# A change to a kernel

A Trainium2 kernel in Tile for eight cores. Each change is traced through the code before it is run; then its result is given, and at the end why.

## The inputs

From the reference program:

~~~python
kernel_name = 'mk_decoder_postln_d1_seqx_r8_0bb897'
~~~

The reference program's inputs, by name, type and shape, before any split over the cores:

~~~text
x: bfloat16 [8, 256, 128]
ctx_1024: bfloat16 [8, 1601, 128]
L0_attn_Wq: bfloat16 [128, 128]
L0_attn_Wk: bfloat16 [128, 128]
L0_attn_Wv: bfloat16 [128, 128]
L0_attn_Wp: bfloat16 [128, 128]
L0_attn_pos_emb_k: bfloat16 [256, 8]
L0_xattn_Wq: bfloat16 [128, 128]
L0_xattn_Wk: bfloat16 [128, 128]
L0_xattn_Wv: bfloat16 [128, 128]
L0_xattn_Wo: bfloat16 [128, 128]
L0_ffn_Wr: bfloat16 [128, 8]
L0_ffn_W1: bfloat16 [8, 128, 512]
L0_ffn_W2: bfloat16 [8, 512, 128]
~~~

## The kernel

This version passes the check below.

~~~python
from concourse import mybir
import concourse.bass as bass
from concourse.libnrt import PhysicalAddress, get_dma_mask_from_physical, logical_to_physical_core_id
BF = mybir.dt.bfloat16
F32 = mybir.dt.float32
F16 = mybir.dt.float16
U32 = mybir.dt.uint32
AF = mybir.ActivationFunctionType
OP = mybir.AluOpType
AX = mybir.AxisListType
PSUM = bass.MemoryType.PSUM
END = object()
GROUP = [list(range(8))]
C = 128
NCH = 2
NB = C // 16
NKT = 13
PREP = (1, 1, 2, 0, 1, 0, 1, 0, 1, 0, 1, 0, 0, 0, 0, 1, 1, 1, 1)
NEXT = (0, 0, 0, 0, 0, 0, 0, 0, 0, 0, 1, 0, 1, 1, 1, 1, 1, 1, 1, 1, 1, 1)
EARLY = 3
SC = 1.0 / (8.0 ** 0.5)
_DBG = False
def input_shard_spec():
    s = ("core_a", "core_b", "hbm")
    return {"x": (s, None, None), "ctx_1024": (s, None, None)}
def kernel(tc, ins, outs):
    nc = tc.nc
    with tc.tile_pool(name="cp", bufs=1) as cp, tc.tile_pool(
        name="wp", bufs=2
    ) as wp, tc.tile_pool(
        name="big", bufs=3, space=PSUM
    ) as pbig, tc.tile_pool(name="ms", bufs=1, space=PSUM) as pms, tc.tile_pool(
        name="ac", bufs=1, space=PSUM
    ) as pac:
        with tc.manual_schedule(engines={mybir.EngineType.PE}):
            _body(tc, nc, ins, outs, cp, wp, pbig, pms, pac)
def _body(tc, nc, ins, outs, cp, wp, pbig, pms, pac):
    V, S, G, T = nc.vector, nc.scalar, nc.gpsimd, nc.tensor
    def dump(name, ap):
        if _DBG:
            d = nc.dram_tensor("dbg_" + name, list(ap.shape), ap.dtype)
            nc.sync.dma_start(out=d[:], in_=ap)
    def load(eng, n, src, shape):
        t = cp.tile(shape, BF, name=n)
        eng.dma_start(out=t[:], in_=src)
        return t
    x_tok = load(nc.sync, "x_tok", ins["x"][0].rearrange("(c p) d -> p c d", p=C), [C, NCH, 128])
    wq = load(nc.scalar, "wq", ins["L0_attn_Wq"][:, :], [128, 128])
    wk = load(nc.sync, "wk", ins["L0_attn_Wk"][:, :], [128, 128])
    posn = load(nc.scalar, "posn", ins["L0_attn_pos_emb_k"].rearrange("(t p) d -> p t d", p=128), [128, 2, 8])
    wv = load(nc.sync, "wv", ins["L0_attn_Wv"][:, :], [128, 128])
    ctx = cp.tile([128, NKT, 128], BF, name="ctx")
    cin = ins["ctx_1024"][0]
    nc.sync.dma_start(out=ctx[:, 0:12, :], in_=cin[0:1536, :].rearrange("(p k) d -> p k d", p=128))
    xk = load(nc.scalar, "xk", ins["L0_xattn_Wk"][:, :], [128, 128])
    nc.sync.dma_start(out=ctx[0:65, 12, :], in_=cin[1536:1601, :])
    xv = load(nc.sync, "xv", ins["L0_xattn_Wv"][:, :], [128, 128])
    wr = load(nc.sync, "wr", ins["L0_ffn_Wr"][:, :], [128, 8])
    warm = cp.tile([128, 512], BF, name="warm")
    V.memset(warm[:], 0.0)
    tab = cp.tile([1, 8], F32, name="tab")
    S.activation(tab[:], warm[0:1, 0:8], AF.Exp)
    pwm = pac.tile([128, 512], F32, name="pwm", tag="acc")
    def spin(n):
        for _ in range(n):
            T.matmul(pwm[:], warm[:, 0:128], warm[:], start=True, stop=True)
    idb = cp.tile([128, 128], BF, name="idb")
    idf = cp.tile([128, 128], F32, name="idf")
    idh = cp.tile([128, 128], F16, name="idh")
    G.memset(idf[:], 1.0)
    G.affine_select(out=idf[:], in_=idf[:], pattern=[[-1, 128]], compare_op=OP.is_equal, fill=0.0, base=0, channel_multiplier=1)
    V.tensor_copy(idb[:], idf[:])
    r4 = cp.tile([8, 4, 32], BF, name="r4")
    G.memset(r4[:], 1.0)
    G.affine_select(out=r4[:], in_=r4[:], pattern=[[-8, 4], [1, 32]], compare_op=OP.is_equal, fill=0.0, base=0, channel_multiplier=-1)
    mj = cp.tile([128, 16], F32, name="mj")
    G.memset(mj[:], SC)
    G.affine_select(out=mj[:], in_=mj[:], pattern=[[8, 16]], compare_op=OP.is_ge, fill=0.0, base=-120, channel_multiplier=1)
    G.affine_select(out=mj[:], in_=mj[:], pattern=[[-8, 16]], compare_op=OP.is_ge, fill=0.0, base=127, channel_multiplier=-1)
    m16 = cp.tile([128, 16], F32, name="m16")
    G.memset(m16[:], 1.0)
    G.affine_select(out=m16[:], in_=m16[:], pattern=[[-8, 16]], compare_op=OP.is_ge, fill=0.0, base=0, channel_multiplier=1)
    G.affine_select(out=m16[:], in_=m16[:], pattern=[[8, 16]], compare_op=OP.is_ge, fill=0.0, base=7, channel_multiplier=-1)
    mh = cp.tile([128, 8, 16], BF, name="mh")
    V.tensor_tensor(out=mh[:], in0=m16[:, 0:8].unsqueeze(2).broadcast_to([128, 8, 16]), in1=m16[:, 8:16].unsqueeze(2).broadcast_to([128, 8, 16]), op=OP.add)
    WqS = cp.tile([128, 4, 4, 8, 4], BF, name="WqS")
    xq = load(nc.gpsimd, "xq", ins["L0_xattn_Wq"][:, :], [128, 128])
    wp_ = load(nc.gpsimd, "wp_", ins["L0_attn_Wp"][:, :], [128, 128])
    xo = load(nc.gpsimd, "xo", ins["L0_xattn_Wo"][:, :], [128, 128])
    vs = cp.tile([128, 2, 16, 32], BF, name="vs")
    G.memset(vs[:], 0.0)
    G.memset(vs[:, :, :, 16:17], 1.0)
    v2 = cp.tile([128, NKT, 16, 32], BF, name="v2")
    G.memset(v2[:, 0:5], 0.0)
    G.memset(WqS[:], 0.0)
    G.memset(v2[:, 5:NKT], 0.0)
    G.memset(v2[:, :, :, 16:17], 1.0)
    epsc = cp.tile([C, 1], F32, name="epsc")
    G.memset(epsc[:], -0.5)
    spin(4)
    xT = cp.tile([128, 256], BF, name="xT")
    px = pms.tile([128, 256], BF, name="px", tag="ms")
    for c in range(NCH):
        T.transpose(px[:, c * C:(c + 1) * C], x_tok[:, c, :], idb[:])
    V.tensor_copy(xT[:], px[:])
    pw = pbig.tile([128, 3, 128], BF, name="pw", tag="big")
    T.transpose(pw[:, 0, :], wq[:], idb[:])
    WqT = cp.tile([128, 128], BF, name="WqT")
    V.tensor_copy(WqT[:], pw[:, 0, :])
    wqR = cp.tile([128, 16, 16, 8], BF, name="wqR")
    for g in range(2):
        V.tensor_copy(wqR[:, g * 8:g * 8 + 8], WqT[:, g * 64:g * 64 + 64].rearrange("p (h d) -> p h d", d=8).unsqueeze(2).broadcast_to([128, 8, 16, 8]))
    eT = cp.tile([8, 512], BF, name="eT")
    ptx = cp.tile([128, 496], BF, name="ptx")
    kh = cp.tile([128, 256], BF, name="kh")
    kl = cp.tile([128, 256], BF, name="kl")
    WkT = cp.tile([128, 128], BF, name="WkT")
    WvT = cp.tile([128, 128], BF, name="WvT")
    V.tensor_copy(idh[:], idf[:])
    def prefix():
        T.transpose(pw[:, 1, :], wk[:], idb[:])
        S.copy(WkT[:], pw[:, 1, :])
        pet = pac.tile([8, 256], BF, name="pet", tag="acc")
        for t in range(2):
            T.transpose(pet[:, t * 128:(t + 1) * 128], posn[:, t, :], idb[:])
        for o, n, i0 in ((127, 128, 128), (255, 128, 0), (0, 127, -128), (383, 128, -127)):
            src = pet[:, i0:i0 + n] if i0 >= 0 else pet[:, -i0:1 - i0].broadcast_to([8, n])
            S.activation(eT[:, o:o + n], src, AF.Copy, scale=2.0)
        pk = pms.tile([128, 256], F32, name="pk", tag="ms")
        T.matmul(pk[:], WkT[:], xT[:], start=True, stop=True)
        S.copy(kh[:], pk[:])
        V.tensor_tensor(out=kl[:], in0=pk[:], in1=kh[:], op=OP.subtract)
        yield
        pp = pac.tile([128, 496], F32, name="pp", tag="acc")
        for k in range(4):
            for g in range(4):
                jr = 4 * g + k
                T.matmul(pp[32 * g:32 * g + 32, :], r4[:, k, :], eT[:, jr:jr + 496], start=(k == 0), stop=(k == 3), skip_group_check=True, tile_position=(0, 32 * g))
        S.copy(ptx[:], pp[:])
        yield
    def late_consts():
        negm = cp.tile([128, 1], F32, name="negm")
        V.tensor_reduce(out=negm[:], in_=idf[:, 1:128:4], axis=AX.X, op=OP.add, negate=True)
        tri = cp.tile([C, C], BF, name="tri")
        G.memset(tri[:], 1.0)
        G.affine_select(out=tri[:], in_=tri[:], pattern=[[1, C]], compare_op=OP.is_ge, fill=0.0, base=0, channel_multiplier=-1)
        ones = cp.tile([C, C], BF, name="ones")
        G.memset(ones[:], 1.0)
        iot = cp.tile([C, 8], F32, name="iot")
        G.iota(iot[:], pattern=[[1, 8]], base=0, channel_multiplier=0, allow_small_or_imprecise_dtypes=True)
        rlt = cp.tile([8, 8, 8], F32, name="rlt")
        G.memset(rlt[:], 1.0)
        G.affine_select(out=rlt[:], in_=rlt[:], pattern=[[1, 8], [-1, 8]], compare_op=OP.is_gt, fill=0.0, base=0, channel_multiplier=0)
        pid = G.partition_id()
        before = cp.tile([8, 8], F32, name="before")
        G.tensor_copy(before[:], rlt[:].rearrange("a p r -> a (p r)")[:, bass.ds(pid * 8, 8)])
        return negm, tri, ones, iot, before
    negm, tri, ones, iot, before = late_consts()
    WF = cp.tile([128, 2, 128], F32, name="WF")
    wrF = cp.tile([128, 8], F32, name="wrF")
    ctxT = cp.tile([128, NKT * 128], BF, name="ctxT")
    NK = 1536 + 65
    kS = cp.tile([128, 4, NK], BF, name="kS")
    onek = cp.tile([32, NK], BF, name="onek")
    G.memset(onek[:], 1.0)
    kT = [cp.tile([128, 1024], BF, name="kTa"), cp.tile([128, NK - 1024], BF, name="kTb")]
    XkT = cp.tile([128, 128], BF, name="XkT")
    XvT = cp.tile([128, 128], BF, name="XvT")
    XqT = cp.tile([128, 128], BF, name="XqT")
    km = cp.tile([128, 4], F32, name="km")
    w12 = []
    def prep():
        pw = pac.tile([128, 6, 128], BF, name="pw2", tag="acc")
        T.transpose(pw[:, 0, :], xk[:], idb[:])
        T.transpose(pw[:, 1, :], xv[:], idb[:])
        T.transpose(pw[:, 5, :], wv[:], idb[:])
        S.copy(XkT[:], pw[:, 0, :])
        pc = pbig.tile([128, 1024], BF, name="pc", tag="big")
        for kt in range(8):
            T.transpose(pc[:, kt * 128:kt * 128 + 128], ctx[:, kt, :], idb[:])
        S.copy(ctxT[:, 0:1024], pc[:])
        yield
        pc = pms.tile([128, NK - 1024], BF, name="pc1", tag="ms")
        for kt in range(8, NKT):
            m = 128 if kt < 12 else 65
            T.transpose(pc[:, (kt % 8) * 128:(kt % 8) * 128 + m], ctx[0:m, kt, :], idb[0:m, 0:m])
        S.copy(ctxT[:, 1024:NK], pc[:])
        S.copy(XvT[:], pw[:, 1, :])
        S.copy(WvT[:], pw[:, 5, :])
        yield
        for half in range(2):
            o, n = (0, 1024) if half == 0 else (1024, NK - 1024)
            pq = pbig.tile([128, 1024], F32, name="pq", tag="big")
            for a in range(0, n, 512):
                b = min(n, a + 512)
                T.matmul(pq[:, a:b], XkT[:], ctxT[:, o + a:o + b], start=True, stop=True)
            S.copy(kT[half][:], pq[:, 0:n])
            for c in range(4):
                for t in range(2):
                    (nc.sync if t else nc.gpsimd).dma_start(out=kS[t:128:4, c, o:o + n], in_=kT[half][32 * c:32 * c + 32, :])
            yield
        for t in range(2, 4):
            nc.sync.dma_start(out=kS[t:128:4, :, :], in_=onek[:].unsqueeze(1).broadcast_to([32, 4, NK]))
        w12.append(load(nc.sync, "w1", ins["L0_ffn_W1"].rearrange("e d f -> d e f"), [128, 8, 512]))
        w12.append(load(nc.sync, "w2", ins["L0_ffn_W2"].rearrange("e (t f) d -> f e t d", f=128), [128, 8, 4, 128]))
        pv = pms.tile([128, 2, 128], F32, name="pv", tag="ms")
        for t in range(2):
            T.matmul(pv[:, t, :], xT[:, t * 128:(t + 1) * 128], WvT[:], start=True, stop=True)
        pvr = pv[:].rearrange("p t (h d) -> p t h d", d=8)
        V.tensor_copy(vs[:, :, :, 0:8], pvr)
        V.tensor_tensor(out=vs[:, :, :, 8:16], in0=pvr, in1=vs[:, :, :, 0:8], op=OP.subtract)
        yield
        T.transpose(pw[:, 2, :], xq[:], idb[:])
        T.transpose(pw[:, 3, :], wp_[:], idb[:])
        T.transpose(pw[:, 4, :], xo[:], idb[:])
        for u in range(2):
            S.copy(WqS[:, :, :, :, u], pw[:, 2, :].rearrange("p (c r d) -> p c r d", c=4, d=8))
        S.copy(XqT[:], pw[:, 2, :])
        S.copy(WF[:], pw[:, 3:5, :])
        G.tensor_copy(wrF[:], wr[:])
        yield
        for k0 in range(0, NKT, 4):
            nk = min(4, NKT - k0)
            m = 128 if nk == 4 else 65
            pq = pac.tile([128, 4, 128], F32, name="pqv", tag="acc")
            for k in range(nk):
                T.matmul(pq[0:m, k, :], ctxT[:, (k0 + k) * 128:(k0 + k) * 128 + m], XvT[:], start=True, stop=True)
            part = (kT[0][:, 0:512], kT[0][:, 512:1024], kT[1][:], km[:, 0:3])[k0 // 4]
            V.tensor_reduce(out=km[:, k0 // 4:k0 // 4 + 1], in_=part, axis=AX.X, op=OP.max, apply_absolute_value=True)
            S.copy(v2[0:m, k0:k0 + nk, :, 0:8], pq[0:m, 0:nk, :].rearrange("p k (h d) -> p k h d", d=8))
            yield
    unsafe = [cp.tile([1, 1], mybir.dt.int32, name=f"unsafe_{i}") for i in range(NCH)]
    accs = [None] * NCH
    crossing = []
    x1 = [cp.tile([C, 128], F32, name=f"x1_{i}") for i in range(NCH)]
    qS = [cp.tile([128, 4, C], BF, name=f"qS_{i}") for i in range(NCH)]
    x2 = [cp.tile([C, 128], F32, name=f"x2_{i}") for i in range(NCH)]
    oh = cp.tile([C, NCH, 8], BF, name="oh")
    ohf = cp.tile([C, NCH, 8], F32, name="ohf")
    x22 = [cp.tile([C, 128], F32, name=f"x22_{i}") for i in range(NCH)]
    ohT = cp.tile([8, NCH, C], F32, name="ohT")
    lim = cp.tile([C, NCH], F32, name="lim")
    fo = [cp.tile([C, 128], F32, name=f"fo_{i}") for i in range(NCH)]
    call = cp.tile([8, 8, 1], F32, name="call")
    land = cp.tile([C, NCH, 8, 128], BF, name="land")
    mine = [cp.tile([C, 128], BF, name=f"mine_{i}") for i in range(NCH)]
    G.memset(land[:], 0.0)
    def layernorm(dst, src):
        st = wp.tile([C, 6], F32, name="bnst")
        mv = wp.tile([C, 2], F32, name="bnmv")
        rs = wp.tile([C, 1], F32, name="bnrs")
        V.bn_stats(out=st[:], in_=src)
        V.bn_aggr(out=mv[:], in_=st[:])
        V.tensor_scalar(out=rs[:], in0=mv[:, 1:2], scalar1=1e-5, scalar2=None, op0=OP.add)
        G.tensor_tensor(out=rs[:], in0=rs[:], in1=epsc[:], op=OP.pow)
        V.tensor_scalar(out=dst, in0=src, scalar1=mv[:, 0:1], scalar2=rs[:], op0=OP.subtract, op1=OP.mult)
    def attn_out(pa, k, res, dst, sp=0):
        ac = wp.tile([128, 4, C], F32, name=f"ac{k}")
        V.tensor_copy(ac[:], pa[:])
        hot(2 * sp)
        yield
        pt = pms.tile([C, 4, 128], F32, name="pd", tag="ms")
        for c in range(4):
            T.transpose(pt[:, c, :], ac[:, c, :], idf[:])
        hot(2 * sp)
        pv = pt[:].rearrange("p c (r i) -> p c r i", i=32)
        rd = wp.tile([C, 4, 4], F32, name=f"rd{k}")
        V.reciprocal(out=rd[:], in_=pv[:, :, :, 16])
        rb = rd[:].unsqueeze(3).broadcast_to([C, 4, 4, 8])
        y = wp.tile([C, 4, 4, 8], F32, name=f"y{k}")
        if k == 0:
            V.tensor_reduce(out=y[:], in_=pv[:, :, :, 0:16].rearrange("p c r (u d) -> p c r d u", u=2), axis=AX.X, op=OP.add)
            V.tensor_tensor(out=y[:], in0=y[:], in1=rb, op=OP.mult)
        else:
            V.tensor_tensor(out=y[:], in0=pv[:, :, :, 0:8], in1=rb, op=OP.mult)
        yield
        pyt = pms.tile([128, C], F32, name="pyt", tag="ms")
        T.transpose(pyt[:], y[:].rearrange("p c r d -> p (c r d)"), idf[:])
        yT = wp.tile([128, C], F32, name=f"yT{k}")
        V.tensor_copy(yT[:], pyt[:])
        hot(sp)
        yield
        pr = pms.tile([C, 128], F32, name="pr", tag="ms")
        T.matmul(pr[:], yT[:], WF[:, k, :], start=True, stop=True)
        hot(5 * sp)
        xr = wp.tile([C, 128], F32, name=f"xr{k}")
        V.tensor_tensor(out=xr[:], in0=pr[:], in1=res, op=OP.add)
        layernorm(dst, xr[:])
    def self_chunk(i):
        cs = slice(i * C, (i + 1) * C)
        HB = NB // 2
        qb = [wp.tile([128, HB, 16, 16], F16, name=f"qb{z}") for z in range(2)]
        qm = [wp.tile([128, 2, HB, 8, 16], BF, name=f"qm{z}") for z in range(2)]
        pq = pms.tile([128, C], F32, name="pqs", tag="ms")
        T.matmul(pq[:], WqT[:], xT[:, cs], start=True, stop=True)
        qh = wp.tile([128, C], BF, name="qh")
        ql = wp.tile([128, C], BF, name="ql")
        V.tensor_scalar(out=qh[:], in0=pq[:], scalar1=SC, scalar2=None, op0=OP.mult)
        V.scalar_tensor_tensor(out=ql[:], in0=pq[:], scalar=SC, in1=qh[:], op0=OP.mult, op1=OP.subtract)
        def mask_q(z):
            for u, q in enumerate((qh, ql)):
                (G if i else V).tensor_tensor(
                    out=qm[z][:, u],
                    in0=q[:, z * 64:z * 64 + 64].rearrange("p (b j) -> p b j", j=16).unsqueeze(2).broadcast_to([128, HB, 8, 16]),
                    in1=mh[:].unsqueeze(1).broadcast_to([128, HB, 8, 16]),
                    op=OP.mult,
                )
        def mask_qb(z, h0, n, src):
            V.tensor_tensor(
                out=qb[z][:, :, h0:h0 + n, :].rearrange("p b h j -> p h b j"),
                in0=src[:, :, z * 64:z * 64 + 64].rearrange("p h (b j) -> p h b j", j=16),
                in1=mj[:].unsqueeze(1).unsqueeze(1).broadcast_to([128, n, HB, 16]),
                op=OP.mult,
            )
        mask_q(0)
        yield
        for g in range(2):
            pqb = pbig.tile([128, 8, C], F32, name="pqb", tag="big")
            for h in range(8):
                T.matmul(pqb[:, h, :], wqR[:, g * 8 + h].rearrange("p j d -> p (j d)"), xT[:, cs], start=True, stop=True)
            for z in range(2):
                mask_qb(z, g * 8, 8, pqb)
            yield
        mask_q(1)
        et = wp.tile([128, 2, 16, C], F16, name="et")
        def flip(u, e):
            pt = (pms if i == 0 or crossing else pbig).tile([128, 2, 2, 2, 128], F16, name="pt", tag="ms" if i == 0 or crossing else "big")
            for t in range(2):
                for b2 in range(2):
                    for hh in range(2):
                        T.transpose(pt[:, t, b2, hh, :], e[:, hh, b2, t * 128:(t + 1) * 128], idh[:])
            ev = et[:].rearrange("p t h (b j) -> p t b h j", j=16)
            for t in range(2):
                V.tensor_copy(ev[:, t, u * 2:u * 2 + 2], pt[:, t].rearrange("p b g (h j) -> p b (g h) j", j=16))
        prev = None
        for u in range(NB // 2):
            pbt = pbig.tile([128, 2, 2, 256], F32, name="pb0", tag="big")
            pb = [pbt[:, 0], pbt[:, 1]]
            for b2 in range(2):
                b = u * 2 + b2
                s0 = i * C + b * 16
                for hh in range(2):
                    T.matmul(pb[hh][:, b2, :], qb[b // HB][:, b % HB, hh * 8:hh * 8 + 8, :].rearrange("p h j -> p (h j)"), ptx[:, 240 - s0:496 - s0], start=(b2 == 0), stop=False, skip_group_check=True)
            yield
            for b2 in range(2):
                b = u * 2 + b2
                for k, (qi, kk) in enumerate(((0, kh), (1, kh), (0, kl))):
                    for hh in range(2):
                        p = slice(hh * 64, hh * 64 + 64)
                        T.matmul(pb[hh][:, b2, :], qm[b // HB][p, qi, b % HB].rearrange("p h j -> p (h j)"), kk[p, :], start=False, stop=(k == 2), skip_group_check=True)
            e = wp.tile([128, 2, 2, 256], F16, name="e")
            mx = [wp.tile([128, 2], F32, name=f"mx{hh}") for hh in range(2)]
            for hh in range(2):
                V.tensor_reduce(out=mx[hh][:], in_=pb[hh], axis=AX.X, op=OP.max, negate=True)
            for hh in range(2):
                for b2 in range(2):
                    S.activation(e[:, hh, b2, :], pb[hh][:, b2, :], AF.Exp, bias=mx[hh][:, b2:b2 + 1])
            yield
            if prev is not None:
                flip(*prev)
                yield
            prev = (u, e)
        flip(*prev)
        yield
        pa = pms.tile([128, 4, C], F32, name="pa", tag="ms")
        for t in range(2):
            for c in range(4):
                for r in range(4):
                    h = 4 * c + r
                    T.matmul(pa[32 * r:32 * r + 32, c, :], vs[:, t, h, :], et[:, t, h, :], start=(t == 0 and c == 0), stop=(t == 1), skip_group_check=True, tile_position=(0, 32 * r))
        yield
        yield from attn_out(pa, 0, x_tok[:, i, :], x1[i][:])
        yield
        px1 = pms.tile([128, C], F32, name="px1", tag="ms")
        T.transpose(px1[:], x1[i][:], idf[0:C, 0:C])
        x1T = wp.tile([128, 2, C], BF, name="x1T")
        V.tensor_copy(x1T[:, 0], px1[:])
        V.tensor_tensor(out=x1T[:, 1], in0=px1[:], in1=x1T[:, 0], op=OP.subtract)
        yield
        pqp = pac.tile([128, C], F32, name="pqp", tag="acc") if i == 0 else pms.tile([128, C], F32, name="pqp", tag="ms")
        T.matmul(pqp[:], XqT[:], x1T[:, 0], start=True, stop=True)
        qk = wp.tile([128, 1], F32, name="qk")
        V.tensor_reduce(out=qk[:], in_=pqp[:], axis=AX.X, op=OP.max, apply_absolute_value=True)
        V.tensor_tensor(out=qk[:], in0=qk[:], in1=km[:, 3:4], op=OP.mult)
        pq2 = pms.tile([128, 4, C], F32, name="pq2", tag="ms")
        for c in range(4):
            for u in range(2):
                T.matmul(pq2[:, c, :], WqS[:, c].rearrange("p r d t -> p (r d t)"), x1T[:, u], start=(u == 0), stop=(u == 1))
        q2h = wp.tile([128, 4, C], BF, name="q2h")
        V.tensor_copy(q2h[:], pq2[:])
        V.scalar_tensor_tensor(out=qS[i][:], in0=q2h[:], scalar=negm[:], in1=pq2[:], op0=OP.mult, op1=OP.add)
        pb = (pac if i == 0 else pms).tile([1, 16], F32, name="pbd", tag="acc" if i == 0 else "ms")
        T.matmul(pb[:], qk[:], m16[:], start=True, stop=True)
        bm = wp.tile([1, 1], F32, name="bm")
        V.tensor_reduce(out=bm[:], in_=pb[:], axis=AX.X, op=OP.max)
        V.tensor_scalar(out=unsafe[i][:], in0=bm[:], scalar1=60.0 / SC, scalar2=None, op0=OP.is_gt)
        yield
    def guard(i):
        val = nc.values_load(unsafe[i][0:1, 0:1], engines=(mybir.EngineType.PE, mybir.EngineType.DVE), min_val=0, max_val=1)
        with tc.If(val > 0, preferred_fallthrough_block=False):
            mxs = wp.tile([C, 16, 2], F32, name="mxs")
            for c in range(4):
                for r in range(4):
                    for half, (o, n) in enumerate(((0, 1024), (1024, NK - 1024))):
                        p = pbig.tile([C, 1024], F32, name="pmx", tag="big")
                        for a in range(0, n, 512):
                            b = min(n, a + 512)
                            T.matmul(p[:, a:b], qS[i][32 * r:32 * r + 32, c, :], kS[32 * r:32 * r + 32, c, o + a:o + b], start=True, stop=True)
                        V.tensor_reduce(out=mxs[:, 4 * c + r, half:half + 1], in_=p[:, 0:n], axis=AX.X, op=OP.max)
            Mx = wp.tile([C, 16, 32], F32, name="Mx")
            V.memset(Mx[:], 0.0)
            V.tensor_reduce(out=Mx[:, :, 2], in_=mxs[:], axis=AX.X, op=OP.max, negate=True)
            pm = pbig.tile([128, 4, C], F32, name="pmt", tag="big")
            for c in range(4):
                T.transpose(pm[:, c, :], Mx[:, 4 * c:4 * c + 4, :].rearrange("p r i -> p (r i)"), idf[:])
            V.tensor_tensor(out=qS[i][:], in0=qS[i][:], in1=pm[:], op=OP.add)
    def cross():
        def av(i, kt, es):
            if kt == 0:
                accs[i] = pac.tile([128, 4, C], F32, name="pa2", tag="acc")
            pa = accs[i]
            m = 128 if kt < 12 else 65
            for c in range(4):
                for r in range(4):
                    T.matmul(pa[32 * r:32 * r + 32, c, :], v2[0:m, kt, 4 * c + r, :], es[r // 2][0:m, r % 2, c, :],
                             start=(kt == 0 and c == 0), stop=(kt == NKT - 1), skip_group_check=True, tile_position=(0, 32 * r))
        prev = None
        for i in range(NCH):
            guard(i)
            for kt in range(NKT):
                m = 128 if kt < 12 else 65
                pbs = [pbig.tile([128, 2, 4, C], F32, name="pbx", tag="big") for _ in range(2)]
                for c in range(4):
                    for r in range(4):
                        T.matmul(pbs[r // 2][0:m, r % 2, c, :], kS[32 * r:32 * r + 32, c, kt * 128:kt * 128 + m], qS[i][32 * r:32 * r + 32, c, :],
                                 start=True, stop=True, skip_group_check=True)
                es = []
                for rp in range(2):
                    e = wp.tile([128, 2, 4, C], BF, name="ex", bufs=5)
                    S.activation(e[0:m], pbs[rp][0:m], AF.Exp, scale=SC)
                    es.append(e)
                yield
                if prev is not None:
                    av(*prev)
                    if prev[1] == NKT - 1:
                        yield prev[0]
                prev = (i, kt, es)
                yield
        av(*prev)
    def post_chunk(i, sp=0):
        yield from attn_out(accs[i], 1, x1[i][:], x2[i][:], sp)
        dump(f"x2_{i}", x2[i][:])
        yield
        px2 = pms.tile([128, C], F32, name="px2", tag="ms")
        T.transpose(px2[:], x2[i][:], idf[:])
        x2T = wp.tile([128, C], F32, name="x2T")
        x2b = wp.tile([128, C], BF, name="x2b")
        V.tensor_copy(x2b[:], px2[:])
        V.tensor_copy(x2T[:], px2[:])
        G.tensor_scalar(out=x22[i][:], in0=x2[i][:], scalar1=2.0, scalar2=None, op0=OP.mult)
        hot(sp)
        yield
        pl = pms.tile([C, 8], F32, name="pl", tag="ms")
        T.matmul(pl[:], x2T[:], wrF[:], start=True, stop=True)
        lg = wp.tile([C, 8], F32, name="lg")
        V.tensor_copy(lg[:], pl[:])
        m8 = wp.tile([C, 8], F32, name="m8")
        ix = wp.tile([C, 8], U32, name="ix")
        V.max(out=m8[:], in_=lg[:])
        V.max_index(out=ix[:], in_max=m8[:], in_values=lg[:])
        ixf = wp.tile([C, 1], F32, name="ixf")
        V.tensor_copy(ixf[:], ix[:, 0:1])
        V.tensor_scalar(out=oh[:, i], in0=iot[:], scalar1=ixf[:], scalar2=None, op0=OP.is_equal)
        nm = wp.tile([C, 1], F32, name="nm")
        V.tensor_scalar(out=nm[:], in0=m8[:, 0:1], scalar1=-1.0, scalar2=None, op0=OP.mult)
        ee = wp.tile([C, 8], F32, name="ee")
        S.activation(ee[:], lg[:], AF.Exp, bias=nm[:])
        sm = wp.tile([C, 1], F32, name="sm")
        V.tensor_reduce(out=sm[:], in_=ee[:], axis=AX.X, op=OP.add)
        V.reciprocal(out=sm[:], in_=sm[:])
        V.tensor_copy(ohf[:, i], oh[:, i])
        ohp = wp.tile([C, 8], F32, name="ohp")
        V.tensor_scalar(out=ohp[:], in0=oh[:, i], scalar1=sm[:], scalar2=None, op0=OP.mult)
        yield
        yield x2b, ohp
    def positions(i):
        ppp = pms.tile([C, 8], F32, name="ppp", tag="ms")
        T.matmul(ppp[:], tri[:], oh[:, i], start=True, stop=(i == 0))
        for j in range(i):
            T.matmul(ppp[:], ones[:], oh[:, j], start=False, stop=(j == i - 1))
        ps = wp.tile([C, 8], F32, name="ps")
        V.tensor_tensor(out=ps[:], in0=ppp[:], in1=ohf[:, i], op=OP.mult)
        V.tensor_reduce(out=lim[:, i:i + 1], in_=ps[:], axis=AX.X, op=OP.add)
        V.tensor_scalar(out=lim[:, i:i + 1], in0=lim[:, i:i + 1], scalar1=-1.0, scalar2=320.5, op0=OP.mult, op1=OP.add)
        poT = pms.tile([8, C], F32, name="poT", tag="ms")
        T.transpose(poT[:], ohf[:, i], idf[:])
        V.tensor_copy(ohT[:, i], poT[:])
    def ffn1(ph, e, x2b):
        for f in range(4):
            T.matmul(ph[:, f, :], w12[0][:, e, f * 128:(f + 1) * 128], x2b[:], start=True, stop=True)
    def ffn2(po, e, hs):
        for f in range(4):
            T.matmul(po[:], hs[:, f, :], w12[1][:, e, f, :], start=(f == 0), stop=(f == 3))
    def relu(eng, hs, ph):
        if eng is S:
            S.activation(hs[:], ph[:], AF.Relu)
        else:
            V.tensor_scalar(out=hs[:], in0=ph[:], scalar1=0.0, scalar2=None, op0=OP.max)
    def axpy(dst, po, scalar, add, minus=False):
        V.scalar_tensor_tensor(out=dst, in0=po, scalar=scalar, in1=add, op0=OP.mult, op1=OP.subtract if minus else OP.add)
    late = []
    def early_post(i):
        for r in post_chunk(i):
            if r is None:
                yield
        x2b, ohp = r
        late.append(r)
        yield
        positions(i)
        yield
        for e in range(EARLY):
            ph = pms.tile([128, 4, C], F32, name="ph", tag="ms")
            ffn1(ph, e, x2b)
            hs = wp.tile([128, 4, C], BF, name="hs")
            relu(V, hs, ph)
            yield
            yield
            po = pms.tile([C, 128], F32, name="po", tag="ms")
            ffn2(po, e, hs)
            axpy(fo[i][:], po[:], ohp[:, e:e + 1], fo[i][:] if e else x2[i][:], e == 0)
            yield
            yield
    def filler(i):
        x2b, ohp = late[0]
        q = []
        def f2():
            e, hs = q.pop(0)
            po = pbig.tile([C, 128], F32, name="pof", tag="big")
            ffn2(po, e, hs)
            tmp = wp.tile([C, 128], F32, name="tmp")
            S.activation(tmp[:], po[:], AF.Copy, scale=ohp[:, e:e + 1])
            G.tensor_tensor(out=fo[i][:], in0=fo[i][:], in1=tmp[:], op=OP.add)
        for e in range(EARLY, 8):
            ph = pbig.tile([128, 4, C], F32, name="phf", tag="big")
            ffn1(ph, e, x2b)
            hs = wp.tile([128, 4, C], BF, name="hsf", bufs=4)
            relu(S, hs, ph)
            q.append((e, hs))
            yield
            if len(q) == 3:
                f2()
                yield
        while q:
            f2()
            yield
    fill = []
    def hot(n):
        for _ in range(n):
            next(fill[0], None)
    def chain(*gens):
        for g in gens:
            yield from g
    def drain(g):
        for _ in g:
            pass
    side = chain(prefix(), prep())
    selfs = chain(*[self_chunk(i) for i in range(1, NCH)])
    for n, _ in enumerate(self_chunk(0)):
        for g, plan in ((side, PREP), (selfs, NEXT)):
            for _ in range(plan[n] if n < len(plan) else 0):
                next(g, None)
    drain(side)
    crossing.append(True)
    others = [selfs]
    for tag in cross():
        if tag is not None:
            others.append(early_post(tag))
        for g in others:
            next(g, None)
    for g in others:
        drain(g)
    out = outs[0]
    with tc.collective(replica_groups=GROUP, shared_outs=[call[:], land[:]], sems=1 + NCH) as cc:
        keep = [None, None]
        def counts():
            pcn = pac.tile([8, 1], F32, name="pcn", tag="acc")
            for i in range(NCH):
                T.matmul(pcn[:], oh[:, i], ones[:, 0:1], start=(i == 0), stop=(i == NCH - 1))
            cnt = cp.tile([8, 1], F32, name="cnt")
            V.tensor_copy(cnt[:], pcn[:])
            inc = cc.remote_dma_broadcast_einops(call[:], cnt[:], remote_sem=cc.sems[0], repeat="R p f -> S p R f")
            cc.wait_inc(cc.sems[0], inc, acquire=[call[:]])
            cm = cp.tile([8, 8], F32, name="cm")
            V.tensor_tensor(out=cm[:], in0=call[:].rearrange("p r f -> p (r f)"), in1=before[:], op=OP.mult)
            base = cp.tile([8, 1], F32, name="base")
            V.tensor_reduce(out=base[:], in_=cm[:], axis=AX.X, op=OP.add)
            return base
        def kept(base):
            pbs = pbig.tile([C, NCH], F32, name="pbs", tag="big")
            for i in range(NCH):
                T.matmul(pbs[:, i:i + 1], ohT[:, i], base[:], start=True, stop=True)
            kp = cp.tile([C, NCH], F32, name="kp")
            V.tensor_tensor(out=kp[:], in0=pbs[:], in1=lim[:], op=OP.is_lt)
            return kp
        def finish(i):
            layernorm(mine[i][:], fo[i][:])
            for arm in tc.SwitchCoreId([mybir.EngineType.Pool]):
                rank = arm.logical % 8
                node0 = arm.logical - rank
                dst = [logical_to_physical_core_id(node0 + r) for r in range(8)]
                if rank == 0:
                    total = 0
                    for r in range(1, 8):
                        total += bin(get_dma_mask_from_physical(dst[r], dst[0])).count("1")
                    cc.wait_inc(cc.sems[1 + i], total, acquire=[land[:, i]])
                else:
                    pa = PhysicalAddress.from_phys(dst[0], node_id=arm.node_id_4)
                    cc.remote_dma(land[:, i, rank, :], mine[i][:], remote_sem=cc.sems[1 + i], pid=pa.pnc, routing_id=pa.rid,
                                  dma_engine_mask=get_dma_mask_from_physical(arm.pa.phys, dst[0]))
            nc.sync.dma_start(out=out[1:8, i * C:(i + 1) * C, :].rearrange("r p d -> p r d"), in_=land[:, i, 1:8, :])
            nc.scalar.dma_start(out=out[0, i * C:(i + 1) * C, :], in_=mine[i][:])
        last = NCH - 1
        fill.append(filler(0))
        for r in post_chunk(last, True):
            pass
        drain(fill[0])
        x2b, ohp = r
        q = []
        base = None
        def f2():
            e, hs = q.pop(0)
            po = (pac if e % 2 else pms).tile([C, 128], F32, name="pot", tag="acc" if e % 2 else "ms")
            ffn2(po, e, hs)
            axpy(fo[last][:], po[:], ohp[:, e:e + 1], fo[last][:] if e else x2[last][:], e == 0)
        for e in range(10):
            if e < 8:
                ph = pbig.tile([128, 4, C], F32, name="pht", tag="big")
                ffn1(ph, e, x2b)
                hs = wp.tile([128, 4, C], BF, name="hst", bufs=4)
                relu(V if e in (3, 5) else S, hs, ph)
                q.append((e, hs))
            if e == 1:
                base = counts()
                positions(last)
            if e > 1:
                f2()
            if e == 7:
                kp = kept(base)
                for i in range(NCH):
                    axpy(fo[i][:], fo[i][:], kp[:, i:i + 1], x22[i][:])
                V.tensor_scalar(out=ohp[:], in0=ohp[:], scalar1=kp[:, last:NCH], scalar2=None, op0=OP.mult)
                finish(0)
        finish(last)
~~~

## The check

Each version is built for the chip and then run in the instruction-level simulator with its race detector on. The run must end, and the outputs must be finite and agree with the reference within bounds. A version can fail by a data race, a semaphore race, a deadlock, NaN or inf, wrong values, a read of memory that it has not written, or a refusal by the build. The simulator fills memory that was never written with NaN and refuses most reads of bytes that still belong to an earlier tile. Tile gives a tile its slot at its first write; tiles of one tag take their slots in the order in which the code first writes them, while other ready work may be reordered; a deadlock over slots is found when the kernel is built.

## Change 1, to the kernel above

~~~diff
--- before.py
+++ after.py
@@ -15,8 +15,8 @@
 NCH = 2
 NB = C // 16
 NKT = 13
-PREP = (1, 1, 2, 0, 1, 0, 1, 0, 1, 0, 1, 0, 0, 0, 0, 1, 1, 1, 1)
-NEXT = (0, 0, 0, 0, 0, 0, 0, 0, 0, 0, 1, 0, 1, 1, 1, 1, 1, 1, 1, 1, 1, 1)
+PREP = (1, 1, 2, 0, 1, 0, 1, 0, 1, 0, 1, 0, 0, 0, 0, 0, 1, 0, 0, 3)
+NEXT = (0, 0, 0, 0, 0, 0, 0, 0, 0, 0, 1, 0, 1, 1, 1, 1, 1, 1, 1, 1, 0, 0)
 EARLY = 3
 SC = 1.0 / (8.0 ** 0.5)
 _DBG = False
@@ -222,11 +222,12 @@
         for k0 in range(0, NKT, 4):
             nk = min(4, NKT - k0)
             m = 128 if nk == 4 else 65
-            pq = pac.tile([128, 4, 128], F32, name="pqv", tag="acc")
+            pq = pbig.tile([128, 4, 128], F32, name="pqv", tag="big")
             for k in range(nk):
                 T.matmul(pq[0:m, k, :], ctxT[:, (k0 + k) * 128:(k0 + k) * 128 + m], XvT[:], start=True, stop=True)
-            part = (kT[0][:, 0:512], kT[0][:, 512:1024], kT[1][:], km[:, 0:3])[k0 // 4]
-            V.tensor_reduce(out=km[:, k0 // 4:k0 // 4 + 1], in_=part, axis=AX.X, op=OP.max, apply_absolute_value=True)
+            if k0 == 0:
+                for j, part in enumerate((kT[0][:, 0:512], kT[0][:, 512:1024], kT[1][:], km[:, 0:3])):
+                    V.tensor_reduce(out=km[:, j:j + 1], in_=part, axis=AX.X, op=OP.max, apply_absolute_value=True)
             S.copy(v2[0:m, k0:k0 + nk, :, 0:8], pq[0:m, 0:nk, :].rearrange("p k (h d) -> p k h d", d=8))
             yield
     unsafe = [cp.tile([1, 1], mybir.dt.int32, name=f"unsafe_{i}") for i in range(NCH)]
@@ -362,6 +363,8 @@
             prev = (u, e)
         flip(*prev)
         yield
+        if crossing:
+            yield
         pa = pms.tile([128, 4, C], F32, name="pa", tag="ms")
         for t in range(2):
             for c in range(4):
@@ -369,14 +372,21 @@
                     h = 4 * c + r
                     T.matmul(pa[32 * r:32 * r + 32, c, :], vs[:, t, h, :], et[:, t, h, :], start=(t == 0 and c == 0), stop=(t == 1), skip_group_check=True, tile_position=(0, 32 * r))
         yield
-        yield from attn_out(pa, 0, x_tok[:, i, :], x1[i][:])
-        yield
+        for _ in attn_out(pa, 0, x_tok[:, i, :], x1[i][:]):
+            yield
+            if crossing:
+                yield
+        yield
+        if crossing:
+            yield
         px1 = pms.tile([128, C], F32, name="px1", tag="ms")
         T.transpose(px1[:], x1[i][:], idf[0:C, 0:C])
         x1T = wp.tile([128, 2, C], BF, name="x1T")
         V.tensor_copy(x1T[:, 0], px1[:])
         V.tensor_tensor(out=x1T[:, 1], in0=px1[:], in1=x1T[:, 0], op=OP.subtract)
         yield
+        if crossing:
+            yield
         pqp = pac.tile([128, C], F32, name="pqp", tag="acc") if i == 0 else pms.tile([128, C], F32, name="pqp", tag="ms")
         T.matmul(pqp[:], XqT[:], x1T[:, 0], start=True, stop=True)
         qk = wp.tile([128, 1], F32, name="qk")
@@ -512,6 +522,7 @@
     def early_post(i):
         for r in post_chunk(i):
             if r is None:
+                yield
                 yield
         x2b, ohp = r
         late.append(r)
~~~

### Trace

1. Hunks in order.
 - `PREP` and `NEXT`: how often `side` and `selfs` advance per yield of `self_chunk(0)`.
 - `pqv`: from `pac`/"acc" (1 slot) to `pbig`/"big" (3 slots). All four `km` reductions move to `k0 == 0`.
 - `self_chunk`: extra yields under `if crossing`, and `yield from attn_out` becomes a `for` loop.
 - `early_post`: a second `yield` for each None.
 No new semaphores or shapes.

2. Yields of `self_chunk(0)`, where `crossing` is empty: n0 (mask_q(0)), n1 and n2 (pqb), n3 and n4 (u=0), n5-n7, n8-n10, n11-n13 (u=1..3 with a flip), n14 (last flip), n15 (pa), n16-n18 (attn_out), n19, n20 (x1T), n21. That is 22. `NEXT` has 22 entries. `PREP` has 20, and missing ones count as 0.

3. `side` has 2 + 10 = 12 yields: prefix 2, ctx 2, halves 2, pv 1, WqS 1, pqv 4. New `PREP` gives 1+1+2 at n0-n2, 1 each at n4, n6, n8, n10 (8 so far), 1 at n16, 3 at n19, so 12. The eighth step, at n10, writes `XqT`, `WqS` and `WF`. The first pqv trip runs at n16 and the last three at n19. `drain(side)` has nothing left to emit.

4. Are `km`'s bytes written before their read? `qk` multiplies by `km[:, 3:4]` in the body after n20. All four reductions are emitted at n16. Their sources `kT[0]` and `kT[1]` were written by `S.copy` in side steps 5 and 6 (n4, n6). The fourth reduction reads `km[:, 0:3]`, written by the three before it. That is a same-engine read after write, which the Trainium skill's Vector page says the automatic DRAIN after each op does not protect, but Tile emits the semaphore for this tracked dependency. Columns are 512, 512, 577 and 3 elements; `j` maps to the same column as `k0 // 4` did. Closed.

5. `v2` is filled by `S.copy(v2[0:m, k0:k0 + nk, ...])` at n16 and n19, before `cross()` emits the first `av`. Trips k0=0, 4, 8 have nk=4, m=128; k0=12 has nk=1, m=65. Unchanged, and 65 rows match what `av` reads at kt=12.

6. PSUM space: a big slot already holds `[128, 8, C]` F32, 4 KiB, two banks; three slots are six banks, with ms and acc one each, eight in all. pqv needs 2 KiB, so it fits in the first bank of a slot and the pool does not grow. Each matmul has start=True, stop=True on its own columns, so a bit clear by a neighbour harms no open sum.

7. Removing pqv from acc leaves pwm, pet, pp, pw2, pqp, pbd, pa2. The last readers of pw2 are the copies at n10; pqp follows after n20. The one slot is free by then.

8. `selfs`: new `NEXT` has ones at index 10 and 12-19, nine steps. Chunk 1 yields s0 (mask), s1, s2 (pqb), s3, s4 (u=0), s5-s7 (u=1 and flip(0)), s8 (u=2, first yield). So n10→s0, n12→s1, n13→s2, n14→s3, n15→s4, n16→s5, n17→s6, n18→s7, n19→s8. The old eleven ended at s10, with no pb0 open.

9. Does pqv meet an open pb0? At n16 `side` runs before `selfs`, so pqv sits after s4, whose exps emptied pb0 of u=0. At n19 the three pqv run after s7 (flip(0) done) and before s8. Each pqv waits only on earlier readers on ACT or DVE, none of which needs pqv. Closed.

10. After s8, however, pb0 of u=2 is open: `start=(b2 == 0), stop=False` has been emitted, the remaining matmuls and the readers have not. `drain(side)` emits nothing, then `guard(0)` comes with 32 `pmx` and one `pmt` in big, then kt=0 takes two `pbx`. Can these cycle? PE is in program order, so pb0's remainder is behind all of them. With pb0 holding one slot, two remain. Each pmx is read by its own `V.tensor_reduce` right away, so two slots recycle through 32 tiles. pmt is read by the add. The two pbx then need exactly the two remaining slots, and their exps depend only on them. Tile allocates from a free pool, not a fixed rotation, so none must take pb0's slot. The next step, s9, finishes pb0. No cycle under that allocation.

11. Does anything damage pb0's partial sum meanwhile? Two live tiles do not share a bank, and the PSUM page states that `first_mm` clears only the bank holding the output. The pmx and pbx matmuls are in other banks, so the written bits in pb0 survive and its later start=False matmuls accumulate.

12. Later trips in cross: kt0 gives s9 (closes) and s10 (flip(1), now in pms because `crossing` is set: 8×128×2 = 2048 bytes, one bank). kt1's first yield opens pb0 of u=3 at s11 after both pbx; its second yield closes it at s12, before kt2's pbx. No further overlap. kt2 gives s13 and s14.

13. Does chunk 1 finish before `guard(1)` loads `unsafe[1]`? The steps needed are s9-s14 (6), extra (7), pa (8), attn_out three doubled (14), yield and extra (16), x1T yield and extra (18), and the body writing `qS[1]` and `unsafe[1]` reaching the last yield (19). Before `guard(1)` cross yields 13×2 = 26 times. The nineteenth falls at kt=9, first half. The margin is seven steps.

14. The one ms slot: pa, pd, pyt, pr and later tiles of chunk 1 now stay open over more yields, but during steps 1-19 cross uses only pac and pbig. `early_post` starts at the tag, after step 26, so nobody else asks for ms. pqp for i=1 is read by `qk` before pq2's first write. Closed.

15. `early_post(0)`: the tag is yielded after `av(0, 12)`, and the first advance emits `V.tensor_copy(ac[:], pa[:])` on `accs[0]` before `av(1, 0)` first writes the next acc tile. The extra yield comes after that copy. Twelve None yields, two more, then 12 for three experts: 26, against 1+1+24 = 26 advances, and `drain(g)` takes any rest. The last `r` is still the tuple, since the added line is inside `if r is None`. `late[0]` and `fo[0]` exist before `filler(0)`.

16. The `for _ in attn_out(...)` form emits the same instructions; `hot(0)` never touches the empty `fill`. No collective or remote semaphore line is changed.

17. No fault was found. The riskiest new access is pb0 of chunk 1, u=2, held over `guard(0)` and the first pbx pair. The free pool of three slots, with immediate readers for pmx and both pbx, closes it. A small residue is the builder's handling of a slot held over an `If`, which the Trainium skill does not describe. The forecast is a pass.

Verdict before the run: it passes the check (chance of passing: 83 in 100).

### Result

The version deadlocked.

~~~text
concourse.bass_interp.DeadlockException: Deadlock detected!
Tile pmx_757 (needed by I-755, BassTileConditionalBlock from kernel.py::410) is waiting for a slot of tag 'big' of pool 'big' (bufs=3); only 1 of that tag's slots is held (by pb0_712), but this control-flow block can't start until as many are free as its body uses.
If the tiles on a line above must be live at the same time, raise bufs= for their tag or give some of them another tag.
Core 0, ins I-896, InstMatmult from kernel.py::445 deadlocked waiting for instruction I-893, InstTensorTensor from kernel.py::426 to complete in instruction I-896
Core 0, ins I-896, InstMatmult from kernel.py::445 deadlocked waiting for instruction I-755, BassTileConditionalBlock from kernel.py::410 to start in instruction I-896
Core 0, ins I-896, InstMatmult from kernel.py::445 deadlocked waiting for instruction I-889, InstMatmult from kernel.py::425 to start in instruction I-896
Core 0, ins I-897, InstMatmult from kernel.py::445 deadlocked waiting for instruction I-893, InstTensorTensor from kernel.py::426 to complete in instruction I-897
Core 0, ins I-897, InstMatmult from kernel.py::445 deadlocked waiting for instruction I-896, InstMatmult from kernel.py::445 to start in instruction I-897
Core 0, ins I-897, InstMatmult from kernel.py::445 deadlocked waiting for instruction I-889, InstMatmult from kernel.py::425 to start in instruction I-897
Core 0, ins I-898, InstMatmult from kernel.py::445 deadlocked waiting for instruction I-896, InstMatmult from kernel.py::445 to start in instruction I-898
Core 0, ins I-899, InstMatmult from kernel.py::445 deadlocked waiting for instruction I-893, InstTensorTensor from /op
~~~

## Trying a fix

The message says that the conditional block I-755 cannot start until as many 'big' slots are free as its body uses, while pb0_712 holds one of the three. The body is the `If` of `guard(0)`, with its `pmx` tiles and `pmt`. The changed `NEXT` gives chunk 1 nine steps; the ninth emits only the `start=(b2 == 0), stop=False` matmuls of u=2. The rest of that sum and its exps come at `cross()`'s first yield, after the block on the manually ordered PE. Block and tile therefore wait for each other. Step 10 saw the open tile but let the body recycle two slots. The two zeros that end `NEXT` set this off. One repair is to close `pb0` before `guard(0)`; restoring them also keeps u=3 from spanning a `pbx` pair. The message is cut at its end.

~~~diff
--- before.py
+++ after.py
@@ -17,5 +17,5 @@
 NKT = 13
 PREP = (1, 1, 2, 0, 1, 0, 1, 0, 1, 0, 1, 0, 0, 0, 0, 0, 1, 0, 0, 3)
-NEXT = (0, 0, 0, 0, 0, 0, 0, 0, 0, 0, 1, 0, 1, 1, 1, 1, 1, 1, 1, 1, 0, 0)
+NEXT = (0, 0, 0, 0, 0, 0, 0, 0, 0, 0, 1, 0, 1, 1, 1, 1, 1, 1, 1, 1, 1, 1)
 EARLY = 3
 SC = 1.0 / (8.0 ** 0.5)
~~~

Eleven steps finish u=2 and the flip of u=1, so no 'big' tile has work behind the block of `guard(0)`. The first trip of `cross()` opens and closes u=3 between its yields. Chunk 1 now needs 17 steps against 26 before `guard(1)`, which leaves more margin. The three late `pqv` tiles still precede the opening of u=2. The remaining risk is a fault in the spread of the yields that the deadlock hid; it looks small. Chance of passing: 91 in 100.

The patched version passed the check.

The run confirms that the build no longer deadlocks; the patched version was not run on a chip. The patch cures the fault by closing `pb0` of u=2 before the block. It gives up the shorter `NEXT`: two steps of chunk 1 return to before `cross()`. Ending `NEXT` in three zeros would stop after `flip(0)`, also with no `pb0` open, but was not tried. No hunk was tested alone.

## Why change 1 failed

The rule comes from the message: a conditional block starts only when as many slots of a tag are free as its body uses. `pmx` and `pmt` outnumber the slots of `big`, so the block needs every one. Before the change, chunk 1 stopped after `flip(1)`, and every `big` tile's readers stood ahead of `guard(0)`.

On a chip. The build stops while the instructions are being ordered, so no program exists and nothing reaches a chip.

The trace in hindsight. Step 10 went wrong. It found the right place and asked whether the open tile can cycle, then closed the point with "two slots recycle through 32 tiles". That treats the `tc.If` body like straight-line code, where each tile takes a slot at its first write. It counted the block's tiles but never the slots that the whole block needs free before it starts.

The printed code already shows the `If` and the held tile; the rule that the block starts only with its slots free is the message's. Step 17 saw a residue in "a slot held over an `If`" but did not follow it; its finding of no fault, and its claim that the free pool closes the point, are false for the same reason as step 10.

Step 8 compared the old end, s10, with the new one and noted that no `pb0` was open before. That difference was the warning, and the patched version goes back to that end. The counts in steps 2, 3, 8, 13 and 15 hold on a recount for the changed version. Step 16's claim that the collective lines are unchanged is also right.

Step 14 is wrong in one premise, though its conclusion stands: `pd`, `pyt` and `pr` are each read before the next yield, and `pa` spans the same single yield as before, so the extra yields hold no `ms` tile open longer. Step 7's list of acc tiles leaves out `pcn` and `pot`, which come after the cross loop and do not change its conclusion.

To carry over. When a change moves where interleaved generators stop, list for each tag the tiles still held at each following `tc.If` and add the slots of that tag its body uses. If they exceed `bufs`, counting only held tiles that the body does not use, and the releasing instructions stand later in a manually ordered engine, the build deadlocks.
